# A change to a kernel

A Trainium2 kernel in raw Bass. Each change is traced through the code before it is run; then its result is given, and at the end why.

## The inputs

From the reference program:

~~~python
kernel_name = 'mk_rec_standalone_d1_rec_r8_6f8892'
~~~

The reference program's inputs, by name, type and shape:

~~~text
r_num_feat1: float32 [2048]
r_num_feat2: float32 [2048]
r_score: float32 [2048]
r_user_id: int32 [2048]
r_cand_item_id: int32 [2048]
r_cand_item_cat: int32 [2048]
r_exp_item_id: int32 [2048, 200]
r_exp_item_cat: int32 [2048, 200]
r_ipv_item_id: int32 [2048, 200]
r_ipv_item_cat: int32 [2048, 200]
L0_rec_emb_item_id: float32 [12500, 64]
L0_rec_emb_item_cat: float32 [1000, 32]
L0_rec_emb_user: float32 [12500, 32]
L0_rec_att_w1: float32 [384, 96]
L0_rec_att_b1: float32 [96]
L0_rec_att_w2: float32 [96, 1]
L0_rec_att_b2: float32 [1]
L0_rec_fc1_w: float32 [322, 200]
L0_rec_fc1_b: float32 [200]
L0_rec_bn1_g: float32 [200]
L0_rec_bn1_b: float32 [200]
L0_rec_bn1_m: float32 [200]
L0_rec_bn1_v: float32 [200]
L0_rec_fc2_w: float32 [200, 80]
L0_rec_fc2_b: float32 [80]
L0_rec_bn2_g: float32 [80]
L0_rec_bn2_b: float32 [80]
L0_rec_bn2_m: float32 [80]
L0_rec_bn2_v: float32 [80]
L0_rec_fc3_w: float32 [80, 1]
L0_rec_fc3_b: float32 [1]
~~~

## The kernel

This version passes the check below. Parts that the changes do not touch are left out, as marked.

~~~python
import concourse.bass as bass
from concourse import mybir
from contextlib import ExitStack
B, L = 2048, 200
D_ID, D_CAT, D_USER = 64, 32, 32
D = D_ID + D_CAT
H1, H2 = 200, 80
BN_EPS = 1e-5
P = 128
SEQS = 2
GB = 16
QUARTERS = P // (SEQS * GB)
LQ = L // QUARTERS
SQ = SEQS * QUARTERS
GROUPS = B // GB
ROW = SEQS * L
TB = 4
BATCHES = [(a, min(TB, LQ - a)) for a in range(0, LQ, TB)]
NB = len(BATCHES)
LC = 10
NC = LQ // LC
PARTS = 3
TBLOCK = 2
# ... lines 24 to 38 stand in the diff
NT = 512
def build(nc, feat1, feat2, score, user_id, cand_id, cand_cat, seq_id, seq_cat,
          emb_id, emb_cat, emb_user, att_w1, att_b1, att_w2, att_b2,
          fc1_w, fc1_b, bn1_g, bn1_b, bn1_m, bn1_v, fc2_w, fc2_b, bn2_g, bn2_b, bn2_m, bn2_v,
          fc3_w, fc3_b, out):
    f32, i32 = mybir.dt.float32, mybir.dt.int32
    ALU, ACT, AX = mybir.AluOpType, mybir.ActivationFunctionType, mybir.AxisListType.X
    bf16, f16 = mybir.dt.bfloat16, mybir.dt.float16
# ... lines 47 to 55 stand in the diff
            return ctx.enter_context(nc.sbuf_tensor(name, shape, dt))
        def pb(name, shape):
            return ctx.enter_context(nc.psum_tensor(name, shape, f32))
        def sem(name):
            return ctx.enter_context(nc.semaphore(name))
# ... lines 61 to 67 stand in the diff
        w2 = sb("w2", [D, 1])
        w2_cols = sb("w2_cols", [D, GB // COLS, P // COLS])
        b2 = sb("b2", [P, 1])
        idx_small = sb("idx_small", [P, 3, CH], i32)
        idx_neg = sb("idx_neg", [P, 3, CH])
        idx_wrapped = sb("idx_wrapped", [P, 3, CH])
# ... lines 74 to 97 stand in the diff
        seq_area = sb("seq_area", [P, GB * SQ * LQ])
        seqT = seq_area[0:D, :].rearrange("d (b q l) -> d b q l", b=GB, q=SQ)
        w_row = sb("w_row", [D, GB, D])
        hid = sb("hid", [D, HB, ROW])
        neg_max = sb("neg_max", [P, SEQS])
        exp_sum = sb("exp_sum", [P, SEQS])
# ... lines 104 to 110 stand in the diff
        def behind_seq(lanes, width):
            used[0] += width
            assert used[0] <= GB * SQ * LQ
            return seq_area[0:lanes, used[0] - width:used[0]]
# ... lines 115 to 126 left out
        score_s = sb("score_s", [P, CH])
        fin = sb("fin", [P, 8, CH])
        tp = [pb(f"tp{u}", [P, TB, P]) for u in range(2)]
        hp = [pb(f"hp{u}", [P, 512]) for u in range(2)]
# ... lines 131 to 145 stand in the diff
        table_ready = sem("table_ready")
        cat_spread = [sem(f"cat_spread{u}") for u in range(2)]
        onehot_ready = sem("onehot_ready")
        cat_put = sem("cat_put")
        cat_taken = sem("cat_taken")
# ... lines 151 to 156 stand in the diff
        setup_step = sem("setup_step")
        att_ready = sem("att_ready")
# ... lines 159 to 162 left out
        idx_loaded = [sem(f"idx_loaded{u}") for u in range(2)]
        idx_step = sem("idx_step")
        idx_ready = sem("idx_ready")
        gathered = [[sem(f"gathered{u}_{j}") for j in range(NB)] for u in range(2)]
        tp_put = sem("tp_put")
        tp_taken = sem("tp_taken")
        w_row_ready = sem("w_row_ready")
        hid_put = sem("hid_put")
# ... lines 171 to 178 left out
        lane_w_ready = sem("lane_w_ready")
        chunk_weighted = sem("chunk_weighted")
        chunk_pooled = sem("chunk_pooled")
# ... lines 182 to 196 left out
        block = ctx.enter_context(nc.Block())
        def groups(eng, body):
            for g in range(PEEL):
                body(g, g % 2, g // 2)
            with eng.Fori(PEEL // 2, GROUPS // 2) as t:
                body(2 * t, 0, t)
                body(2 * t + 1, 1, t)
            body(GROUPS, 0, GROUPS // 2)
        @block.sync
        def _(sp):
            def col(v):
                return v.rearrange("(n a) -> n a", a=1)
            sp.dma_start(idx_small[:, 0, :], cand_id.rearrange("(p c) -> p c", c=CH)).then_inc(small_loaded, 16)
# ... lines 210 to 240 stand in the diff
            sp.dma_start(fc3_s[:, :], fc3_w).then_inc(mlp_loaded, 16)
            sp.dma_start(fc3_bias[:, :], fc3_b.rearrange("(a n) -> a n", a=1).to_broadcast([P, 1])).then_inc(mlp_loaded, 16)
            sp.dma_start(score_s[:, :], score.rearrange("(p c) -> p c", c=CH)).then_inc(mlp_loaded, 16)
            for n, v in enumerate((fc1_b, bn1_g, bn1_b, bn1_m, bn1_v)):
                for c in range(2):
# ... lines 246 to 264 stand in the diff
            sp.dma_start(fc1_s[D_USER:D_USER + 2, :], fc1_w[0:2, :]).then_inc(late_loaded, 16)
            sp.dma_start(fc1_s[0:D_USER, :], fc1_w[2:2 + D_USER, :]).then_inc(late_loaded, 16)
            sp.dma_start(fc1_x[:, :, :], fc1_w[2 + D_USER:, :].rearrange("(a p) n -> p a n", p=D)).then_inc(late_loaded, 16)
            sp.dma_start(fc2_s[:, :, :], fc2_w.rearrange("(a p) n -> p a n", p=H1C)).then_inc(late_loaded, 16)
            sp.wait_ge(fin_step, 6)
# ... lines 270 to 274 left out
        def _(pool):
            def gather(dst, table, at):
                return pool.indirect_dma_start(out=dst, out_offset=None, in_=table,
                                               in_offset=bass.IndirectOffsetOnAxis(ap=at, axis=0))
            pool.memset(ident[:, :], 0.0).then_inc(consts_made, 1)
            pool.memset(shift[:, :], 0.0).then_inc(consts_made, 1)
            pool.wait_ge(consts_made, 1)
# ... lines 282 to 294 stand in the diff
                if isinstance(g, int) and g == 1:
                    pool.wait_ge(candT_put, CH // TB)
# ... lines 297 to 302 stand in the diff
                    if chunks > need and not (isinstance(g, int) and g < 2):
# ... lines 304 to 318 stand in the diff
                    pe.wait_ge(candT_taken, k - 1)
                for i in range(TB):
                    last = nc.tensor.transpose(tp[k % 2][0:D, i, :], cand_rows[:, c + i, :], ident[:, :])
                last.then_inc(candT_put, 1)
            pe.wait_ge(att_ready, 1)
# ... lines 324 to 330 left out
            def add_logits(b, k):
                pe.wait_ge(hid_ready, GB * b + COLS * (k + 1))
                if k == 0 and not (isinstance(b, int) and b == 0):
                    pe.wait_ge(logit_ready, b)
                for c in range(COLS):
                    m = P // COLS
                    last = nc.tensor.matmul(lp[c * m:(c + 1) * m, 0:ROW], w2_cols[:, k, :], hid[:, (COLS * k + c) % HB, :],
                                            start=(k == 0), stop=(k == GB // COLS - 1))
                last.then_inc(logit_add, 1)
            def body(g, u, t):
                first = isinstance(g, int) and g == 0
                second = isinstance(g, int) and g == 1
                last_one = isinstance(g, int) and g == GROUPS
                b = g - 1
                if not first:
                    pe.wait_ge(w_row_ready, b + 1)
                    pe.wait_ge(tp_taken, NB * (b + 1))
# ... lines 348 to 355 left out
                def look_up(j):
# ... lines 357 to 361 left out
                    for i in range(n):
                        at = (a + i - OBLOCKS[m][0][0]) * P
                        for c in range(CC):
                            last = nc.tensor.matmul(cp[(u + j) % 2][:, i * PARTS * D_CAT:(i + 1) * PARTS * D_CAT],
# ... lines 366 to 368 left out
                    last.then_inc(cat_put, 1)
                def spread_weights():
# ... lines 371 to 376 stand in the diff
                        last = nc.tensor.matmul(sp_w, shift[:, P - GB * (q + 1):2 * P - GB * (q + 1)],
# ... lines 378 to 385 stand in the diff
                if not last_one:
                    look_up(0)
                if not first:
                    add_logits(b, GB // COLS - 1)
                if not last_one:
# ... lines 391 to 401 stand in the diff
                        tile = tp[(u + j) % 2]
                        pe.wait_ge(gathered[u][j], 16 * n * (t + 1))
                        pe.wait_ge(cat_taken, k + 1)
                        if not (isinstance(g, int) and g == 0 and j < 2):
                            pe.wait_ge(tp_taken, k - 1)
                        for i in range(n):
# ... lines 408 to 413 stand in the diff
                        else:
                            pe.wait_ge(tp_taken, NB * GROUPS)
# ... lines 416 to 423 stand in the diff
            pe.wait_ge(user_taken, CH // TB)
            pe.wait_ge(poolT_ready, GROUPS)
            for k in range(B // NT):
# ... lines 427 to 439 left out
                for c in range(2):
                    last = nc.tensor.matmul(lp[0:H2, :], fc2_s[:, c, :], h1T[:, c, :], start=(c == 0), stop=(c == 1))
                last.then_inc(h2_put, 1)
            pe.wait_ge(h2_ready, B // NT)
            for c in range(CH):
                last = nc.tensor.matmul(sp_m[:, c:c + 1], h2T[:, c::CH], fc3_s[:, :], start=True, stop=True)
# ... lines 446 to 458 stand in the diff
                               bias=b1[:, :]).then_inc(tgt_taken, 1)
            act.wait_ge(tgt_taken, B // NT)
            def body(g, u, t):
                first = isinstance(g, int) and g == 0
                last_one = isinstance(g, int) and g == GROUPS
                b = g - 1
                if not first:
# ... lines 466 to 477 left out
                    for s in range(SEQS):
                        act.activation(prob[:, s, :], prob[:, s, :], ACT.Exp, bias=neg_max[:, s:s + 1],
                                       accum_out=exp_sum[:, s:s + 1]).then_inc(exp_ready, 1)
                def norm_weights():
                    act.wait_ge(inv_ready, b + 1)
                    for s in range(SEQS):
                        last = act.activation(prob[:, s, :], prob[:, s, :], ACT.Copy, scale=inv_sum[:, s:s + 1])
                    last.then_inc(prob_ready, 1)
                def lane_weights():
                    act.wait_ge(spread_put, b + 1)
# ... lines 488 to 493 stand in the diff
                                   ACT.Copy).then_inc(poolT_ready, 1)
                if not last_one:
                    for j, (a, n) in enumerate(BATCHES):
# ... lines 497 to 505 stand in the diff
                        act.wait_ge(tp_put, NB * g + j + 1)
                        if j == 0 and not first:
                            act.wait_ge(hid_put, GB * g)
# ... lines 509 to 521 stand in the diff
            act.activation(bn1_w[:, 1, :], bn1_w[:, 0, :], ACT.Sqrt).then_inc(bn_sqrt, 1)
# ... lines 523 to 537 left out
        def _(dve):
# ... lines 539 to 545 left out
            for n, size in enumerate(sizes):
                last = nc.vector.tensor_scalar(idx_neg[:, n, :], idx_small[:, n, :], 0.0, float(size), ALU.is_lt, ALU.mult)
            link(last)
            link(nc.vector.tensor_tensor(idx_wrapped[:, :, :], idx_small[:, :, :], idx_neg[:, :, :], ALU.add))
# ... lines 550 to 576 stand in the diff
            link(nc.vector.tensor_copy(cat_parts[:, :, 1, :], cat_left[0]))
            link(nc.vector.tensor_tensor(cat_left[1], cat_left[0], cat_parts[:, :, 1, :], ALU.subtract))
            dve.wait_ge(rows_numbered, 1)
# ... lines 580 to 598 stand in the diff
                first = isinstance(g, int) and g == 0
# ... lines 600 to 605 stand in the diff
                    k = NO * g + m
                    if m >= OB:
                        dve.wait_ge(cat_put, NB * g + TBLOCK * (m - OB + 1))
                    elif not first:
                        dve.wait_ge(cat_put, NB * g)
                    lo = OBLOCKS[m][0][0] * P
                    w = sum(n for _, n in OBLOCKS[m]) * P
                    for c in range(halves[0] * CC // 2, (halves[-1] + 1) * CC // 2):
                        last = nc.vector.tensor_scalar(onehot[m % OB][:, c, 0:w], cat_of[u][:, lo:lo + w],
# ... lines 615 to 617 left out
                def take_cat(j):
                    a, n = BATCHES[j]
                    dve.wait_ge(cat_put, NB * g + j + 1)
                    nc.vector.tensor_reduce(rows[u][:, a:a + n, D_ID:D],
                                            cp[(u + j) % 2][:, 0:n * PARTS * D_CAT].rearrange(
                                                "p (l k d) -> p l d k", k=PARTS, d=D_CAT), AX, ALU.add).then_inc(cat_taken, 1)
# ... lines 624 to 645 stand in the diff
                def behind(j):
# ... lines 647 to 654 stand in the diff
                            make_onehot(kind, (n,))
                def finish_pooling(b):
                    dve.wait_ge(chunk_pooled, NC * (b + 1))
# ... lines 658 to 675 left out
                if not first:
                    dve.wait_ge(logit_ready, b + 1)
                    nc.vector.tensor_reduce(neg_max[:, :], prob[:, :, :], AX, ALU.max, negate=True).then_inc(max_ready, 1)
# ... lines 679 to 681 left out
                if not first:
# ... lines 683 to 689 stand in the diff
                        behind(j)
                else:
                    for c in range(NC):
                        weight_chunk(b, v, c)
                        add_chunk(b, c)
                    finish_pooling(b)
            for g in range(PEEL):
                body(g, g % 2, g // 2)
            with dve.Fori(PEEL // 2, GROUPS // 2 - 1) as t:
                body(2 * t, 0, t)
                body(2 * t + 1, 1, t)
            body(GROUPS - 2, 0, GROUPS // 2 - 1)
            body(GROUPS - 1, 1, GROUPS // 2 - 1)
            body(GROUPS, 0, GROUPS // 2)
            dve.wait_ge(mlp_loaded, MLP_LOADS)
            for src, w in ((bn1, bn1_w), (bn2, bn2_w)):
                last = nc.vector.tensor_scalar(w[:, 0, :], src[:, 4, :], BN_EPS, None, ALU.add)
            last.then_inc(bn_step, 1)
# ... lines 708 to 727 left out
def kernel(**inputs):
# ... lines 729 to 731 left out
    def lanes(exp, ipv):
        x = np.stack([np.asarray(exp), np.asarray(ipv)]).reshape(SEQS, GROUPS, GB, QUARTERS, LQ)
        return x.transpose(1, 0, 3, 2, 4).reshape(GROUPS * P, LQ)
# ... lines 735 to 742 stand in the diff
        given[n] = inputs["L0_rec_" + n]
    arrays, args = {}, []
    for n, a in given.items():
# ... lines 746 to 752 left out
~~~

## The check

Each version is built for the chip and then run in the instruction-level simulator with its race detector on. The run must end, and the outputs must be finite and agree with the reference within bounds. A version can fail by a data race, a semaphore race, a deadlock, NaN or inf, wrong values, a read of memory that it has not written, or a refusal by the build. The simulator fills memory that was never written with NaN and refuses most reads of bytes that still belong to an earlier tile.

## Change 1, to the kernel above

~~~diff
--- before.py
+++ after.py
@@ -24,15 +24,21 @@
 OB = 3
 OBLOCKS = [BATCHES[m:m + TBLOCK] for m in range(0, NB, TBLOCK)]
 NO = len(OBLOCKS)
-BEHIND = {1: [(3, 0)], 2: [(3, 1)], 3: [(4, 0), ("p", 0)], 4: [(4, 1), ("p", 1)], 5: [(5, 0), ("w", 0)],
-          6: [(5, 1), ("a", 0)], 7: [(6, 0), ("w", 1)], 8: [(6, 1), ("a", 1)], 9: [("w", 2), ("p", 2)],
-          10: [("a", 2)], 11: [("p", 3)]}
+BEHIND = {1: [(3, 0)], 2: [(3, 1)], 3: [(4, 0), ("p", 0)], 4: [(4, 1), ("p", 1)], 5: [(5, 0), ("s", (0, 1))],
+          6: [(5, 1), ("s", (2, 3))], 7: [(6, 0), ("s", (4, 5)), ("a", 0)], 8: [("c", 0), (6, 1), ("s", (6, 7))],
+          9: [("p", 2), ("s", (8, 9)), ("a", 1)], 10: [("s", (10, 11, 12))], 11: [("p", 3), ("s", (13, 14)), ("a", 2)],
+          12: [("s", (15, 16))]}
+PREPARE = 5
+WEIGHT_AFTER = {5: 0, 7: 1, 9: 2}
+KEY = 1024
+WB = 2
+ROUNDS = -(-LQ // 8)
+SORT_STEPS = 4 + 2 * ROUNDS - 1
 TAIL = 3
 COLS = 4
 HB = 8
 PEEL = 4
 AHEAD = 2
-PIECES = 8
 CH = B // P
 EARLY = 3
 H1C = H1 // 2
@@ -47,9 +53,8 @@
     N_ID, N_CAT, N_USER = emb_id.shape[0], emb_cat.shape[0], emb_user.shape[0]
     CC = -(-N_CAT // P)
     FULL = N_CAT // P
-    assert N_CAT <= 2048
-    PW = B * SQ * LQ // (PIECES * P)
-    cat_fixed = nc.dram_tensor("cat_fixed", (GROUPS, LQ * P), f16, kind="Internal").ap()
+    assert N_CAT <= KEY <= 2048 and N_ID * KEY < 1 << 24
+    cat_turned = nc.dram_tensor("cat_turned", (GROUPS, LQ * P), f16, kind="Internal").ap()
     ctx = ExitStack()
     with ctx:
         def sb(name, shape, dt=f32):
@@ -61,7 +66,7 @@
         ident = sb("ident", [P, P])
         shift = sb("shift", [P, 2 * P - GB])
         gather_lanes = sb("gather_lanes", [P, SEQS * GB])
-        w1_abcd = sb("w1_abcd", [D, 4, D])
+        w_prod = sb("w_prod", [D, D])
         w_seq = sb("w_seq", [D, D])
         w_tgt = sb("w_tgt", [D, D])
         b1 = sb("b1", [D, 1])
@@ -74,24 +79,29 @@
         idx_fixed = sb("idx_fixed", [P, 3, CH], i32)
         candT = sb("candT", [D, B])
         tgtT = sb("tgtT", [D, B])
-        user_rows = sb("user_rows", [P, CH, D_USER])
-        late = sb("late", [P, SEQS * B])
-        poolT = late[0:D, :].rearrange("d (s b) -> d s b", s=SEQS)
-        assert 5 * PW <= SEQS * B
-        cat_raw = [late[:, n * PW:(n + 1) * PW].bitcast(i32) for n in range(2)]
-        cat_neg = late[:, 2 * PW:3 * PW]
-        cat_wrapped = late[:, 3 * PW:4 * PW]
-        cat_ok = [late[:, 4 * PW + n * PW // 2:4 * PW + (n + 1) * PW // 2].bitcast(f16) for n in range(2)]
+        poolT = sb("poolT", [D, SEQS, B])
         table_row = sb("table_row", [P, CC])
         table_row_i = sb("table_row_i", [P, CC], i32)
         cat_parts = sb("cat_parts", [P, CC, PARTS, D_CAT], bf16)
         cat_of = [sb(f"cat_of{u}", [P, LQ * P], f16) for u in range(2)]
         onehot = [sb(f"onehot{n}", [P, CC, TBLOCK * TB * P], bf16) for n in range(OB)]
-        idx_raw = [sb(f"idx_raw{u}", [P, LQ], i32) for u in range(2)]
-        grp_neg = sb("grp_neg", [P, LQ])
-        grp_wrapped = sb("grp_wrapped", [P, LQ])
+        idx_raw = [sb(f"idx_raw{u}", [P, 2, LQ], i32) for u in range(2)]
+        grp_neg = sb("grp_neg", [P, 2, LQ])
+        grp_wrapped = sb("grp_wrapped", [P, 2, LQ])
+        grp_ok = grp_neg
+        keys = [sb("keys0", [P, LQ]), grp_wrapped[:, 0, :]]
+        sorted_keys = sb("sorted_keys", [P, ROUNDS * 8])
+        key_i = sb("key_i", [P, LQ], i32)
+        key_hi = sb("key_hi", [P, LQ], i32)
+        is_other = grp_neg[:, 1, :]
+        cat_lane = sb("cat_lane", [P, LQ])
+        cat16 = sb("cat16", [LQ, P], f16)
+        others = sb("others", [P, 1])
+        steps_needed = [sb(f"steps_needed{u}", [1, 1], i32) for u in range(2)]
+        last_item = sb("last_item", [P, D_ID])
         idx = [sb(f"idx{u}", [P, LQ], i32) for u in range(2)]
         rows = [sb(f"rows{u}", [P, LQ, D]) for u in range(2)]
+        user_rows = rows[0][:, 0:CH, 0:D_USER]
         cand_rows = rows[1][:, 0:CH, :]
         cat_table = rows[1][:, 2 * CH:2 * CH + CC, 0:D_CAT]
         cat_left = [rows[1][:, 2 * CH:2 * CH + CC, (1 + n) * D_CAT:(2 + n) * D_CAT] for n in range(2)]
@@ -104,7 +114,8 @@
         inv_sum = sb("inv_sum", [P, SEQS])
         prob = sb("prob", [P, SEQS, L])
         lane_w = sb("lane_w", [P, LQ])
-        weighted = sb("weighted", [P, LC, D])
+        weighted = [sb(f"weighted{n}", [P, LC, D]) for n in range(WB)]
+        w1_abc = weighted[1][0:D, 0:3, :]
         partial = sb("partial", [P, NC, D])
         pooled = sb("pooled", [P, D])
         used = [0]
@@ -131,15 +142,20 @@
         lp = pb("lp", [P, 512])
         cp = [pb(f"cp{u}", [P, 512]) for u in range(2)]
         misc = pb("misc", [P, 512])
+        turned, lane_counts = misc[0:LQ, P:2 * P], misc[0:1, 2 * P:3 * P]
         sp_w, sp_p, sp_m = misc[:, 0:LQ], misc[0:D, 64:64 + SEQS * GB], misc[:, 96:96 + CH]
         consts_made = sem("consts_made")
         att_loaded = sem("att_loaded")
         mlp_loaded = sem("mlp_loaded")
         small_loaded = sem("small_loaded")
-        cat_raw_loaded = [sem(f"cat_raw_loaded{n}") for n in range(2)]
-        cat_step = sem("cat_step")
-        cat_piece_ready = sem("cat_piece_ready")
-        cat_stored = [sem(f"cat_stored{n}") for n in range(PIECES)]
+        sort_step = sem("sort_step")
+        sorted_ready = sem("sorted_ready")
+        cat_lane_ready = sem("cat_lane_ready")
+        turned_put = sem("turned_put")
+        cat16_ready = sem("cat16_ready")
+        cat_stored = sem("cat_stored")
+        count_ready = sem("count_ready")
+        last_item_loaded = sem("last_item_loaded")
         table_loaded = sem("table_loaded")
         table_cleared = sem("table_cleared")
         rows_numbered = sem("rows_numbered")
@@ -151,6 +167,7 @@
         shift_ready = sem("shift_ready")
         small_fixed = sem("small_fixed")
         small_gathered = sem("small_gathered")
+        user_gathered = sem("user_gathered")
         late_loaded = sem("late_loaded")
         user_put = sem("user_put")
         user_taken = sem("user_taken")
@@ -210,31 +227,27 @@
             sp.dma_start(idx_small[:, 1, :], cand_cat.rearrange("(p c) -> p c", c=CH)).then_inc(small_loaded, 16)
             sp.dma_start(idx_small[:, 2, :], user_id.rearrange("(p c) -> p c", c=CH)).then_inc(small_loaded, 16)
             def load_idx(g, u):
-                sp.dma_start(idx_raw[u][:, :], seq_id[bass.ds(g * P, P), :]).then_inc(idx_loaded[u], 16)
+                sp.dma_start(idx_raw[u][:, 0, :], seq_id[bass.ds(g * P, P), :]).then_inc(idx_loaded[u], 16)
+                sp.dma_start(idx_raw[u][:, 1, :], seq_cat[bass.ds(g * P, P), :]).then_inc(idx_loaded[u], 16)
             def spread_cat(g, u):
-                sp.dma_start(cat_of[u][:, :], cat_fixed[bass.ds(g, 1), :].to_broadcast([P, LQ * P])).then_inc(cat_spread[u], 16)
-            def load_piece(n):
-                if n >= 2:
-                    sp.wait_ge(cat_piece_ready, n - 1)
-                sp.dma_start(cat_raw[n % 2], seq_cat[n * P:(n + 1) * P, :]).then_inc(cat_raw_loaded[n % 2], 16)
-            def store_piece(n):
-                sp.wait_ge(cat_piece_ready, n + 1)
-                k = GROUPS // PIECES
-                sp.dma_start(cat_fixed[n * k:(n + 1) * k, :].rearrange("g (r c) -> (g r) c", c=PW),
-                             cat_ok[n % 2]).then_inc(cat_stored[n], 16)
-            load_piece(0)
+                sp.wait_ge(cat16_ready, g + 1)
+                sp.nop(nofuse=True)
+                sp.dma_start(cat_turned[bass.ds(g, 1), :].rearrange("a (l p) -> (a l) p", p=P), cat16[:, :]).then_inc(cat_stored, 16)
+                sp.wait_ge(cat_stored, 16 * (g + 1))
+                sp.nop(nofuse=True)
+                if not (isinstance(g, int) and g < 2):
+                    sp.wait_ge(onehot_ready, NO * (g - 1))
+                    sp.nop(nofuse=True)
+                sp.dma_start(cat_of[u][:, :], cat_turned[bass.ds(g, 1), :].to_broadcast([P, LQ * P])).then_inc(cat_spread[u], 16)
             load_idx(0, 0)
-            load_piece(1)
             load_idx(1, 1)
             sp.wait_ge(table_cleared, 1)
             sp.dma_start(cat_table[:, 0:FULL, :], emb_cat[0:FULL * P, :].rearrange("(c p) d -> p c d", p=P)).then_inc(table_loaded, 16)
             if N_CAT > FULL * P:
                 sp.dma_start(cat_table[0:N_CAT - FULL * P, FULL, :], emb_cat[FULL * P:, :]).then_inc(table_loaded, 16)
-            store_piece(0)
-            sp.wait_ge(cat_stored[0], 16)
-            spread_cat(0, 0)
-            spread_cat(1, 1)
-            sp.dma_start(w1_abcd[:, :, :], att_w1.rearrange("(a p) n -> p a n", p=D)).then_inc(att_loaded, 16)
+            sp.dma_start(last_item[:, :], emb_id[N_ID - 1:N_ID, :].to_broadcast([P, D_ID])).then_inc(last_item_loaded, 16)
+            sp.dma_start(w1_abc, att_w1[0:3 * D, :].rearrange("(a p) n -> p a n", p=D)).then_inc(att_loaded, 16)
+            sp.dma_start(w_prod[:, :], att_w1[3 * D:, :]).then_inc(att_loaded, 16)
             sp.dma_start(b1[:, :], col(att_b1)).then_inc(att_loaded, 16)
             sp.dma_start(w2[:, :], att_w2).then_inc(att_loaded, 16)
             sp.dma_start(b2[:, :], att_b2.rearrange("(a n) -> a n", a=1).to_broadcast([P, 1])).then_inc(att_loaded, 16)
@@ -246,19 +259,19 @@
                     sp.dma_start(bn1[:, n, c:c + 1], col(v)[c * H1C:(c + 1) * H1C, :]).then_inc(mlp_loaded, 16)
             for n, v in enumerate((fc2_b, bn2_g, bn2_b, bn2_m, bn2_v)):
                 sp.dma_start(bn2[:, n, :], col(v)).then_inc(mlp_loaded, 16)
-            for n in range(2, PIECES):
-                load_piece(n)
-                store_piece(n - 1)
-            store_piece(PIECES - 1)
-            for n in range(1, PIECES):
-                sp.wait_ge(cat_stored[n], 16)
-            with sp.Fori(1, GROUPS // 2) as t:
+            def feed(g, u, more=True):
+                if more:
+                    sp.wait_ge(sorted_ready, g + 1)
+                    sp.nop(nofuse=True)
+                    load_idx(g + 2, u)
+                spread_cat(g, u)
+            for g in range(2):
+                feed(g, g)
+            with sp.Fori(1, GROUPS // 2 - 1) as t:
                 for u in range(2):
-                    g = 2 * t + u
-                    sp.wait_ge(idx_ready, g - 1)
-                    load_idx(g, u)
-                    sp.wait_ge(onehot_ready, NO * (g - 1))
-                    spread_cat(g, u)
+                    feed(2 * t + u, u)
+            for g in range(GROUPS - 2, GROUPS):
+                feed(g, g % 2, more=False)
             sp.wait_ge(hid_put, GB * GROUPS)
             sp.dma_start(smallT[D_USER:D_USER + 1, :], feat1.rearrange("(a n) -> a n", a=1)).then_inc(late_loaded, 16)
             sp.dma_start(smallT[D_USER + 1:D_USER + 2, :], feat2.rearrange("(a n) -> a n", a=1)).then_inc(late_loaded, 16)
@@ -282,13 +295,17 @@
             pool.affine_select(out=ident[:, :], in_=ident[:, :], compare_op=ALU.not_equal, fill=1.0, base=0,
                                pattern=[[-1, P]], channel_multiplier=1).then_inc(consts_made, 1)
             pool.iota(table_row_i[:, :], pattern=[[P, CC]], base=0, channel_multiplier=1).then_inc(rows_numbered, 1)
+            pool.wait_ge(last_item_loaded, 16)
             pool.wait_ge(small_fixed, 1)
             for c in range(CH):
                 gather(cand_rows[:, c, 0:D_ID], emb_id, idx_fixed[:, 0, c:c + 1]).then_inc(small_gathered, 16)
                 gather(cand_rows[:, c, D_ID:D], emb_cat, idx_fixed[:, 1, c:c + 1]).then_inc(small_gathered, 16)
-                gather(user_rows[:, c, :], emb_user, idx_fixed[:, 2, c:c + 1]).then_inc(small_gathered, 16)
             def body(g, u, t):
-                if isinstance(g, int) and g >= GROUPS:
+                if isinstance(g, int) and g == GROUPS:
+                    pool.wait_ge(chunk_pooled, NC * (g - 1))
+                    pool.nop(nofuse=True)
+                    for c in range(CH):
+                        gather(user_rows[:, c, :], emb_user, idx_fixed[:, 2, c:c + 1]).then_inc(user_gathered, 16)
                     return
                 pool.wait_ge(idx_ready, g + 1)
                 pool.nop(nofuse=True)
@@ -297,6 +314,9 @@
                     pool.nop(nofuse=True)
                     pool.wait_ge(table_ready, 1)
                     pool.nop(nofuse=True)
+                pool.wait_ge(count_ready, g + 1)
+                pool.nop(nofuse=True)
+                needed = pool.value_load(steps_needed[u][0:1, 0:1])
                 need = 0
                 for j, (a, n) in enumerate(BATCHES):
                     chunks = (a + n + LC - 1) // LC
@@ -304,15 +324,25 @@
                         pool.wait_ge(chunk_pooled, NC * (g - 2) + chunks)
                         pool.nop(nofuse=True)
                         need = chunks
-                    for l in range(a, a + n):
-                        gather(rows[u][:, l, 0:D_ID], emb_id, idx[u][:, l:l + 1]).then_inc(gathered[u][j], 16)
+                    with pool.If(needed > a):
+                        for l in range(a, a + n):
+                            gather(rows[u][:, l, 0:D_ID], emb_id, idx[u][:, l:l + 1]).then_inc(gathered[u][j], 16)
+                    with pool.Else():
+                        pool.tensor_copy(rows[u][:, a:a + n, 0:D_ID],
+                                         last_item[:, :].unsqueeze(1).to_broadcast([P, n, D_ID])).then_inc(gathered[u][j], 16 * n)
             groups(pool, body)
         @block.tensor
         def _(pe):
+            pe.wait_ge(consts_made, 3)
+            def turn_indices(n):
+                pe.wait_ge(cat_lane_ready, n + 1)
+                pe.nop(nofuse=True)
+                nc.tensor.transpose(turned, cat_lane[:, :], ident[:, :])
+                nc.tensor.transpose(lane_counts, others[:, :], ident[:, :]).then_inc(turned_put, 1)
+            turn_indices(0)
             pe.wait_ge(table_ready, 1)
             pe.wait_ge(shift_ready, 1)
-            pe.wait_ge(consts_made, 3)
-            pe.wait_ge(small_gathered, 16 * 3 * CH)
+            pe.wait_ge(small_gathered, 16 * 2 * CH)
             for c in range(0, CH, TB):
                 k = c // TB
                 if k >= 2:
@@ -371,6 +401,9 @@
                     pe.wait_ge(prob_ready, b + 1)
                     if not second:
                         pe.wait_ge(poolT_ready, g - 1)
+                    else:
+                        pe.wait_ge(cat16_ready, 2)
+                        pe.wait_ge(count_ready, 2)
                     if not (isinstance(b, int) and b == 0):
                         pe.wait_ge(lane_w_ready, b)
                     for q in range(SQ):
@@ -378,8 +411,11 @@
                                                 prob[:, q // QUARTERS, (q % QUARTERS) * LQ:(q % QUARTERS + 1) * LQ],
                                                 start=(q == 0), stop=(q == SQ - 1))
                     last.then_inc(spread_put, 1)
-                def gather_pooled(b):
+                def gather_pooled(b, after_turn=True):
                     pe.wait_ge(pooled_ready, b + 1)
+                    if after_turn:
+                        pe.wait_ge(cat16_ready, b + 3)
+                        pe.wait_ge(count_ready, b + 3)
                     if not (isinstance(b, int) and b == 0):
                         pe.wait_ge(poolT_ready, b)
                     nc.tensor.matmul(sp_p, pooled[:, :], gather_lanes[:, :], start=True, stop=True).then_inc(pool_put, 1)
@@ -391,11 +427,18 @@
                     for j in range(1, AHEAD):
                         look_up(j)
                 if not first and not second:
-                    gather_pooled(g - 2)
+                    gather_pooled(g - 2, after_turn=not last_one)
                 if not last_one:
                     for j, (a, n) in enumerate(BATCHES):
                         if j == EARLY and not first:
                             spread_weights()
+                        if j == PREPARE and not (isinstance(g, int) and g == GROUPS - 1):
+                            if first:
+                                pe.wait_ge(cat16_ready, 1)
+                                pe.wait_ge(count_ready, 1)
+                            else:
+                                pe.wait_ge(lane_w_ready, g)
+                            turn_indices(g + 1)
                         if j + AHEAD < NB:
                             look_up(j + AHEAD)
                         k = NB * g + j
@@ -408,6 +451,8 @@
                             last = nc.tensor.transpose(tile[0:D, i, :], rows[u][:, a + i, :], ident[:, :])
                         last.then_inc(tp_put, 1)
                 else:
+                    spread_weights()
+                    pe.wait_ge(user_gathered, 16 * CH)
                     for k in range(CH // TB):
                         if k >= 2:
                             pe.wait_ge(user_taken, k - 1)
@@ -416,8 +461,7 @@
                         for i in range(TB):
                             last = nc.tensor.transpose(tp[k % 2][0:D_USER, i, :], user_rows[:, k * TB + i, :], ident[:, :])
                         last.then_inc(user_put, 1)
-                    spread_weights()
-                    gather_pooled(b)
+                    gather_pooled(b, after_turn=False)
             groups(pe, body)
             pe.wait_ge(mlp_loaded, MLP_LOADS)
             pe.wait_ge(late_loaded, LATE_LOADS)
@@ -446,13 +490,19 @@
             last.then_inc(y_put, 1)
         @block.scalar
         def _(act):
+            def keep_cats(n):
+                act.wait_ge(turned_put, n + 1)
+                if not (isinstance(n, int) and n == 0):
+                    act.wait_ge(cat_stored, 16 * n)
+                act.activation(cat16[:, :], turned, ACT.Copy).then_inc(cat16_ready, 1)
+            keep_cats(0)
             def take_small(k, dst, w, put, taken):
                 act.wait_ge(put, k + 1)
                 act.activation(dst.rearrange("d (p c) -> d c p", c=CH)[:, k * TB:(k + 1) * TB, :],
                                tp[k % 2][0:w, :, :], ACT.Copy).then_inc(taken, 1)
             for k in range(CH // TB):
                 take_small(k, candT[:, :], D, candT_put, candT_taken)
-            act.wait_ge(att_loaded, 64)
+            act.wait_ge(att_loaded, 80)
             for k in range(B // NT):
                 act.wait_ge(tgt_put, k + 1)
                 act.activation(tgtT[:, k * NT:(k + 1) * NT], hp[k % 2][0:D, :], ACT.Identity,
@@ -488,6 +538,16 @@
                     if not (isinstance(b, int) and b == 0):
                         act.wait_ge(pooled_ready, b)
                     act.activation(lane_w[:, :], sp_w, ACT.Copy).then_inc(lane_w_ready, 1)
+                def weight(b, v, c):
+                    act.wait_ge(lane_w_ready, b + 1)
+                    if c >= WB:
+                        act.wait_ge(chunk_pooled, NC * b + c - WB + 1)
+                    elif not (isinstance(b, int) and b == 0):
+                        act.wait_ge(chunk_pooled, NC * b)
+                    for l in range(LC):
+                        last = act.activation(weighted[c % WB][:, l, :], rows[v][:, c * LC + l, :], ACT.Copy,
+                                              scale=lane_w[:, c * LC + l:c * LC + l + 1])
+                    last.then_inc(chunk_weighted, 1)
                 def keep_pooled(b):
                     act.wait_ge(pool_put, b + 1)
                     act.activation(poolT[:, :, bass.ds(b * GB, GB)], sp_p.rearrange("d (s b) -> d s b", s=SEQS),
@@ -497,9 +557,6 @@
                         if j == 1 and not first:
                             norm_weights()
                         if j == 2 and not (isinstance(g, int) and g < 2):
-                            if isinstance(g, int) and g == 2:
-                                for k in range(PIECES):
-                                    act.wait_ge(cat_stored[k], 16)
                             keep_pooled(g - 2)
                         if j == EARLY and not first:
                             lane_weights()
@@ -509,13 +566,17 @@
                         act.activation(seqT[:, :, :, a:a + n].rearrange("d b q l -> d q b l"),
                                        tp[(u + j) % 2][0:D, 0:n, :].rearrange("d l (q b) -> d q b l", q=SQ),
                                        ACT.Copy).then_inc(tp_taken, 1)
+                        if j == PREPARE and not (isinstance(g, int) and g == GROUPS - 1):
+                            keep_cats(g + 1)
+                        if j in WEIGHT_AFTER and not first:
+                            weight(b, 1 - u, WEIGHT_AFTER[j])
                 else:
                     norm_weights()
                     keep_pooled(g - 2)
+                    lane_weights()
                     act.wait_ge(hid_put, GB * GROUPS)
                     for k in range(CH // TB):
                         take_small(k, smallT[0:D_USER, :], D_USER, user_put, user_taken)
-                    lane_weights()
                     keep_pooled(b)
             groups(act, body)
             act.wait_ge(bn_step, 1)
@@ -550,27 +611,63 @@
             for n, size in enumerate(sizes):
                 last = nc.vector.tensor_scalar(idx_fixed[:, n, :], idx_wrapped[:, n, :], 0.0, float(size - 1), ALU.max, ALU.min)
             last.then_inc(small_fixed, 1)
-            def fix_idx(g, u):
-                dve.wait_ge(idx_loaded[u], 8 * (g - u) + 16)
-                nc.vector.tensor_scalar(grp_neg[:, :], idx_raw[u][:, :], 0.0, float(N_ID), ALU.is_lt, ALU.mult).then_inc(idx_step, 1)
-                dve.wait_ge(idx_step, 2 * g + 1)
-                nc.vector.tensor_tensor(grp_wrapped[:, :], idx_raw[u][:, :], grp_neg[:, :], ALU.add).then_inc(idx_step, 1)
-                dve.wait_ge(idx_step, 2 * g + 2)
-                if not (isinstance(g, int) and g < 2):
-                    dve.wait_ge(tp_put, NB * (g - 1))
-                nc.vector.tensor_scalar(idx[u][:, :], grp_wrapped[:, :], 0.0, float(N_ID - 1), ALU.max, ALU.min).then_inc(idx_ready, 1)
-            fix_idx(0, 0)
-            def fix_piece(n):
-                dve.wait_ge(cat_raw_loaded[n % 2], 16 * (n // 2 + 1))
-                nc.vector.tensor_scalar(cat_neg, cat_raw[n % 2], 0.0, float(N_CAT), ALU.is_lt, ALU.mult).then_inc(cat_step, 1)
-                dve.wait_ge(cat_step, 2 * n + 1)
-                nc.vector.tensor_tensor(cat_wrapped, cat_raw[n % 2], cat_neg, ALU.add).then_inc(cat_step, 1)
-                dve.wait_ge(cat_step, 2 * n + 2)
-                if n >= 2:
-                    dve.wait_ge(cat_stored[n - 2], 16)
-                nc.vector.tensor_scalar(cat_ok[n % 2], cat_wrapped, 0.0, float(N_CAT - 1), ALU.max, ALU.min).then_inc(cat_piece_ready, 1)
+            def sort_step_of(n, u, k):
+                V = nc.vector
+                if k == 0:
+                    dve.wait_ge(idx_loaded[u], 16 * (n - u) + 32)
+                    if not (isinstance(n, int) and n == 0):
+                        dve.wait_ge(idx_ready, n)
+                    for c, size in enumerate((N_ID, N_CAT)):
+                        last = V.tensor_scalar(grp_neg[:, c, :], idx_raw[u][:, c, :], 0.0, float(size), ALU.is_lt, ALU.mult)
+                    last.then_inc(sort_step, 1)
+                    return
+                dve.wait_ge(sort_step, (SORT_STEPS - 1) * n + k)
+                if k >= 4:
+                    dve.nop(nofuse=True)
+                if k == 1:
+                    V.tensor_tensor(grp_wrapped[:, :, :], idx_raw[u][:, :, :], grp_neg[:, :, :], ALU.add).then_inc(sort_step, 1)
+                elif k == 2:
+                    for c, size in enumerate((N_ID, N_CAT)):
+                        last = V.tensor_scalar(grp_ok[:, c, :], grp_wrapped[:, c, :], 0.0, float(size - 1), ALU.max, ALU.min)
+                    last.then_inc(sort_step, 1)
+                elif k == 3:
+                    V.scalar_tensor_tensor(out=keys[0][:, :], in0=grp_ok[:, 0, :], scalar=float(-KEY),
+                                           in1=grp_ok[:, 1, :], op0=ALU.mult, op1=ALU.add).then_inc(sort_step, 1)
+                elif k % 2 == 0:
+                    r = (k - 4) // 2
+                    V.max(sorted_keys[:, 8 * r:8 * r + 8], keys[r % 2][:, :]).then_inc(
+                        sorted_ready if r == ROUNDS - 1 else sort_step, 1)
+                else:
+                    r = (k - 5) // 2
+                    V.match_replace(keys[(r + 1) % 2][:, :], sorted_keys[:, 8 * r:8 * r + 8], keys[r % 2][:, :],
+                                    float(-KEY * N_ID)).then_inc(sort_step, 1)
+            def decode(n, u):
+                V = nc.vector
+                top_key = float((N_ID - 1) * KEY)
+                dve.wait_ge(sorted_ready, n + 1)
+                if not (isinstance(n, int) and n == 0):
+                    dve.wait_ge(turned_put, n)
+                V.tensor_scalar(key_i[:, :], sorted_keys[:, 0:LQ], top_key, None, ALU.add).then_inc(idx_step, 1)
+                V.tensor_scalar(is_other[:, :], sorted_keys[:, 0:LQ], KEY - top_key, 0.0, ALU.is_ge, ALU.add,
+                                accum_out=others[:, :])
+                dve.wait_ge(idx_step, 2 * n + 1)
+                V.tensor_scalar(key_hi[:, :], key_i[:, :], KEY.bit_length() - 1, None, ALU.logical_shift_right).then_inc(idx_step, 1)
+                dve.wait_ge(idx_step, 2 * n + 2)
+                V.scalar_tensor_tensor(out=cat_lane[:, :], in0=key_hi[:, :], scalar=float(-KEY), in1=key_i[:, :],
+                                       op0=ALU.mult, op1=ALU.add).then_inc(cat_lane_ready, 1)
+                if not (isinstance(n, int) and n < 2):
+                    dve.wait_ge(tp_put, NB * (n - 1))
+                V.tensor_scalar(idx[u][:, :], key_hi[:, :], -1.0, float(N_ID - 1), ALU.mult, ALU.add).then_inc(idx_ready, 1)
+            def count_steps(n, u):
+                dve.wait_ge(turned_put, n + 1)
+                nc.vector.tensor_reduce(steps_needed[u][:, :], lane_counts, AX, ALU.max).then_inc(count_ready, 1)
             nc.vector.memset(cat_table[:, :, :], 0.0).then_inc(table_cleared, 1)
-            fix_piece(0)
+            for k in range(SORT_STEPS):
+                sort_step_of(0, 0, k)
+            decode(0, 0)
+            for k in range(SORT_STEPS):
+                sort_step_of(1, 1, k)
+            count_steps(0, 0)
             dve.wait_ge(table_loaded, 16 * (1 + (N_CAT > FULL * P)))
             link(nc.vector.tensor_copy(cat_parts[:, :, 0, :], cat_table[:, :, :]))
             link(nc.vector.tensor_tensor(cat_left[0], cat_table[:, :, :], cat_parts[:, :, 0, :], ALU.subtract))
@@ -580,19 +677,17 @@
             nc.vector.tensor_copy(table_row[:, :], table_row_i[:, :])
             nc.vector.tensor_copy(cat_parts[:, :, 2, :], cat_left[1]).then_inc(table_ready, 1)
             dve.wait_ge(table_ready, 1)
-            for n in range(1, PIECES):
-                fix_piece(n)
-            dve.wait_ge(att_loaded, 64)
+            dve.wait_ge(att_loaded, 80)
             link(nc.vector.memset(w2_cols[:, :, :], 0.0))
             nc.vector.tensor_copy(w2_cols[:, :, :].rearrange("d a b -> d (a b)")[:, 0::P // COLS + 1],
                                   w2[:, :].to_broadcast([D, GB // COLS]))
-            nc.vector.tensor_tensor(w_seq[:, :], w1_abcd[:, 0, :], w1_abcd[:, 2, :], ALU.add)
+            nc.vector.tensor_tensor(w_seq[:, :], w1_abc[:, 0, :], w1_abc[:, 2, :], ALU.add)
             dve.wait_ge(consts_made, 3)
             nc.vector.tensor_reduce(gather_lanes[:, :].rearrange("p (s b) -> p s b", s=SEQS),
                                     ident[:, :].rearrange("p (s q b) -> p s b q", s=SEQS, q=QUARTERS), AX, ALU.add)
             nc.vector.tensor_copy(shift[:, P - GB:P].rearrange("p (k c) -> p k c", c=COLS),
                                   ident[:, :].rearrange("p (c k) -> p k c", c=COLS)[:, 0:GB // COLS, :]).then_inc(shift_ready, 1)
-            nc.vector.tensor_tensor(w_tgt[:, :], w1_abcd[:, 1, :], w1_abcd[:, 2, :], ALU.subtract).then_inc(att_ready, 1)
+            nc.vector.tensor_tensor(w_tgt[:, :], w1_abc[:, 1, :], w1_abc[:, 2, :], ALU.subtract).then_inc(att_ready, 1)
             dve.wait_ge(att_ready, 1)
             dve.wait_ge(candT_taken, CH // TB)
             def body(g, u, t):
@@ -600,6 +695,7 @@
                 last_one = isinstance(g, int) and g == GROUPS
                 b = g - 1
                 v = 1 - u
+                more_to_sort = not (isinstance(g, int) and g >= GROUPS - 2)
                 def make_onehot(m, halves=(0, 1)):
                     if m == 0:
                         dve.wait_ge(cat_spread[u], 16 * (t + 1))
@@ -624,22 +720,24 @@
                 def weight_chunk(b, v, c):
                     if c == 0:
                         dve.wait_ge(lane_w_ready, b + 1)
-                    if not (isinstance(b, int) and b == 0 and c == 0):
-                        dve.wait_ge(chunk_pooled, NC * b + c)
+                    if c >= WB:
+                        dve.wait_ge(chunk_pooled, NC * b + c - WB + 1)
+                    elif not (isinstance(b, int) and b == 0):
+                        dve.wait_ge(chunk_pooled, NC * b)
                     ls = slice(c * LC, (c + 1) * LC)
-                    nc.vector.tensor_tensor(weighted[:, :, :], rows[v][:, ls, :],
+                    nc.vector.tensor_tensor(weighted[c % WB][:, :, :], rows[v][:, ls, :],
                                             lane_w[:, ls].unsqueeze(2).to_broadcast([P, LC, D]),
                                             ALU.mult).then_inc(chunk_weighted, 1)
                 def add_chunk(b, c):
                     dve.wait_ge(chunk_weighted, NC * b + c + 1)
-                    nc.vector.tensor_reduce(partial[:, c, :], weighted[:, :, :].rearrange("p l d -> p d l"), AX,
+                    nc.vector.tensor_reduce(partial[:, c, :], weighted[c % WB][:, :, :].rearrange("p l d -> p d l"), AX,
                                             ALU.add).then_inc(chunk_pooled, 1)
                 def make_right_sides(quarter):
                     if quarter == 0 and not first:
                         dve.wait_ge(hid_put, GB * g)
                     for i in range(quarter * GB // 4, (quarter + 1) * GB // 4):
                         last = nc.vector.scalar_tensor_tensor(
-                            out=w_row[:, i, :], in0=w1_abcd[:, 3, :], scalar=candT[:, bass.ds(g * GB + i, 1)],
+                            out=w_row[:, i, :], in0=w_prod[:, :], scalar=candT[:, bass.ds(g * GB + i, 1)],
                             in1=w_seq[:, :], op0=ALU.mult, op1=ALU.add)
                     if quarter == 3:
                         last.then_inc(w_row_ready, 1)
@@ -647,8 +745,11 @@
                     for kind, n in BEHIND.get(j, []):
                         if kind == "p":
                             make_right_sides(n)
-                        elif kind == "w" and not first:
-                            weight_chunk(b, v, n)
+                        elif kind == "s" and more_to_sort:
+                            for k in n:
+                                sort_step_of(g + 2, u, k)
+                        elif kind == "c" and not (isinstance(g, int) and g == GROUPS - 1):
+                            count_steps(g + 1, v)
                         elif kind == "a" and not first:
                             add_chunk(b, n)
                         elif isinstance(kind, int):
@@ -683,7 +784,7 @@
                     dve.wait_ge(exp_ready, SEQS * (b + 1))
                     nc.vector.reciprocal(inv_sum[:, :], exp_sum[:, :]).then_inc(inv_ready, 1)
                 if not last_one and not (isinstance(g, int) and g == GROUPS - 1):
-                    fix_idx(g + 1, v)
+                    decode(g + 1, v)
                 if not last_one:
                     for j in range(AHEAD + 1, NB):
                         take_cat(j)
@@ -735,8 +836,7 @@
     nc = bacc.Bacc("TRN2", target_bir_lowering=False, num_devices=1)
     given = {n: inputs[n] for n in ("r_num_feat1", "r_num_feat2", "r_score", "r_user_id", "r_cand_item_id", "r_cand_item_cat")}
     given["seq_item_id"] = lanes(inputs["r_exp_item_id"], inputs["r_ipv_item_id"])
-    cats = lanes(inputs["r_exp_item_cat"], inputs["r_ipv_item_cat"]).reshape(GROUPS, P, LQ).transpose(0, 2, 1)
-    given["seq_item_cat"] = cats.reshape(PIECES * P, -1)
+    given["seq_item_cat"] = lanes(inputs["r_exp_item_cat"], inputs["r_ipv_item_cat"])
     for n in ("emb_item_id", "emb_item_cat", "emb_user", "att_w1", "att_b1", "att_w2", "att_b2",
               "fc1_w", "fc1_b", "bn1_g", "bn1_b", "bn1_m", "bn1_v",
               "fc2_w", "fc2_b", "bn2_g", "bn2_b", "bn2_m", "bn2_v", "fc3_w", "fc3_b"):
~~~

### Trace

**Step 1, the diff in order.**
- Constants: `BEHIND` drops "w", gains "s" and "c"; `PREPARE`, `WEIGHT_AFTER`, `KEY`, `WB`, `ROUNDS`, `SORT_STEPS` are new.
- Memory: `cat_turned` replaces `cat_fixed`. `late`, its piece buffers and `w1_abcd` go. Sort buffers, `cat16`, `steps_needed`, `last_item` and a second `weighted` arrive. `user_rows` aliases `rows[0]`, and `w1_abc` aliases `weighted[1]`.
- PSUM bank `misc` gains `turned` and `lane_counts`.
- Semaphores for sort, turn, store, count and user gather.
- Sync: two index loads per group, then `feed`.
- Pool: `value_load`, `If`/`Else` with a copy; users gathered last.
- PE: `turn_indices`, moved waits, moved `spread_weights`.
- ACT: `keep_cats`, `weight`. DVE: `sort_step_of`, `decode`, `count_steps`.
- Host: plain lanes for categories.

**Step 2, sort counts.** LQ = 50, so `ROUNDS` = 7 and `SORT_STEPS` = 17, k = 0..16. Steps 0..15 add one to `sort_step` and k = 16 adds one to `sorted_ready`. The wait `(SORT_STEPS - 1) * n + k` gives 16n + k: group 0 reaches 16, and group 1 then waits for 17 at k = 1. `BEHIND` covers s 0..16 exactly. `idx_loaded[u]` waits for 32 at n = 0 and 64 at n = 2, which is both DMAs of every load so far. The counts agree.

**Step 3, key arithmetic.** A key is cat − 1024·id, exact below 2^24 by the assert. `key_i` = (N_ID−1−id)·1024 + cat, and the shift by 10 gives N_ID−1−id. `cat_lane` is then cat and `idx` is id. `is_other` tests key ≥ −(N_ID−2)·1024, true exactly when id ≤ N_ID−2. Descending keys put the last item at the end, so `needed > a` being false means batch a holds only that item. Ids and cats move together, and the printed softmax and pooling are sums over positions.

**Step 4, aliased sort buffers.** `keys[1]` is `grp_wrapped[:, 0, :]`, last read as indices at k = 2 and first overwritten at k = 5. Could sorting g+2 overwrite `sorted_keys` before `decode(g+1)` reads it? Step k = 0 waits `idx_ready, n` with n = g+2, the last increment of `decode(g+1)`. That closes it.

**Step 5, weighting on two engines.** ACT makes chunks 0, 1 and 2. For c < 2 it waits `chunk_pooled, NC * b`; for c = 2 it waits 5b+1, so `weighted[0]` is free. DVE's `add_chunk(b, 2)` waits `chunk_weighted` 5b+3. A later DVE chunk 3 waits `chunk_pooled` 5b+2, and its increment follows ACT's three. The tail calls for chunks 3 and 4 are in omitted lines. `w1_abc` is read before `att_ready`, long before ACT first writes `weighted[1]` in g = 1. `att_loaded` has five DMAs, 80.

**Step 6, the `misc` bank.** PE writes `turned` and `lane_counts`; ACT reads the first and DVE the second. At g = 0 PE waits `cat16_ready, 1` and `count_ready, 1` before turning again; g = 1 waits for 2 in `spread_weights`; from g = 2 `gather_pooled(g - 2)` waits g+1 on both. `lane_w_ready, g` covers the read of `sp_w`. PE writes are therefore fenced. ACT's `keep_cats` and DVE's `count_steps` both follow `turned_put` and neither waits for the other, and the Trainium skill's PSUM page says even two reads of one bank and quadrant collide on the chip. This stays a possible conflict: DVE reads only at j = 8, or in setup after sorting group 1, while ACT reads much earlier.

**Step 7, Pool and Sync.** `value_load` follows `count_ready, g + 1`. `steps_needed[u]` is overwritten two groups later, after DVE has waited on logits that depend on the old group's gathers. Both branches add 16·n to `gathered[u][j]`. The copy reads `last_item` after `last_item_loaded, 16`, and shares the gathers' `chunk_pooled` guard. `user_rows` in `rows[0]` waits `NC * (GROUPS - 1)` = 635, when group 126 is pooled. `feed` peels its last two groups, and `cat_of` reuse waits for `onehot_ready`.

**Step 8, space.** Growth is about 6.2 KB against some 3.2 KB freed. CC comes from the table shape and the omitted allocations are unknown, so no total can be formed.

**Step 9, who turns indices, and for which n?** DVE calls `decode(0, 0)` in setup, then `decode(g + 1, v)` under `not (isinstance(g, int) and g == GROUPS - 1)`. DVE has its own loop, ending at `GROUPS // 2 - 1`, with `body(GROUPS - 2, ...)` and `body(GROUPS - 1, ...)` called on Python integers. The exclusion works there: n = 0..127, so `cat_lane_ready` ends at 128.

PE has the same test: `if j == PREPARE and not (isinstance(g, int) and g == GROUPS - 1)`. PE, however, runs `groups(pe, body)`, which the diff leaves alone:
`with eng.Fori(PEEL // 2, GROUPS // 2) as t:` then `body(2 * t + 1, 1, t)`.
GROUPS is 128. Integer calls are g = 0, 1, 2, 3 and 128. The loop takes t = 2..63, hence g = 4..127. Is the bound exclusive? The old Sync loop `Fori(1, GROUPS // 2)` loaded groups 2..127, and `body(GROUPS, ...)` follows this loop separately, so it is.

Group 127 is therefore a loop expression on PE, never a Python integer, and the exclusion cannot act.

**Step 10, the last loop trip.** At t = 63, u = 1, j = 5, PE passes `lane_w_ready, g` = 127 and enters `turn_indices(g + 1)` with n = 128. It executes `pe.wait_ge(cat_lane_ready, n + 1)`, which needs 129. Only `decode` increments that semaphore, 128 times in all. PE stops before the transposes of batch 5. ACT in the same trip then waits at j = 5 for `tp_put`, and DVE later waits for look-ups PE never issues. ACT has the same flaw of its own: `keep_cats(128)` would wait `turned_put` 129. Nothing supplies either count.

**Step 11, remaining end code.** The moved `spread_weights`, user transposes and `gather_pooled(b, after_turn=False)` in `body(GROUPS)` lie after the stall and are never reached.

**Step 12, weighing.** The wait for 129 is certain on every schedule. The unordered ACT and DVE reads of `misc` could come first if read pairs are flagged, but that is only possible. The forecast is a hang in the last group, because PE and ACT do not peel group 127 while their guards assume it is an integer.

Verdict before the run: it deadlocks (chance of passing: 4 in 100).

### Result

The version failed with a data race.

~~~text
PsumBankConflict: PSUM bank conflict (core 0): DVE READ(misc) and the earlier Activation READ(misc) both use PSUM bank 7, partitions 0-31, and nothing orders them: the earlier instruction is Activation instruction #1 and engine DVE is only synchronized with Activation instructions through #0.
Prior Instruction I-5624 : ACT Activation wait:S[turned_put]>=1 out=[dt.float16@cat16_set:[[128, 50], [1, 128]]] in=[dt.float32@misc_set+128:[[512, 50], [1, 128]], 0, 1, 0] func=ActivationFunctionType.Copy  update:S[cat16_ready]++1
Current Instruction I-6837 : DVE TensorReduce wait:S[turned_put]>=1 out=[dt.int32@steps_needed0_set:[[1, 1], [1, 1]]] in=[dt.float32@misc_set+256:[[512, 1], [1, 128]]] op=AluOpType.max axis=AxisListType.X  update:S[count_ready]++1
~~~

## Trying a fix

Step 6 found this fault: `keep_cats(0)` (ACT, `misc_set+128`) and `count_steps` (DVE, `misc_set+256`) both wait only `turned_put` 1 and read bank 7, partitions 0-31. A repair must order the DVE read behind `cat16_ready`. Step 10's hang also needs group 127 peeled for PE and ACT.

~~~diff
--- before.py
+++ after.py
@@ -216,7 +216,9 @@
             for g in range(PEEL):
                 body(g, g % 2, g // 2)
-            with eng.Fori(PEEL // 2, GROUPS // 2) as t:
+            with eng.Fori(PEEL // 2, GROUPS // 2 - 1) as t:
                 body(2 * t, 0, t)
                 body(2 * t + 1, 1, t)
+            body(GROUPS - 2, 0, GROUPS // 2 - 1)
+            body(GROUPS - 1, 1, GROUPS // 2 - 1)
             body(GROUPS, 0, GROUPS // 2)
         @block.sync
@@ -660,5 +662,5 @@
                 V.tensor_scalar(idx[u][:, :], key_hi[:, :], -1.0, float(N_ID - 1), ALU.mult, ALU.add).then_inc(idx_ready, 1)
             def count_steps(n, u):
-                dve.wait_ge(turned_put, n + 1)
+                dve.wait_ge(cat16_ready, n + 1)
                 nc.vector.tensor_reduce(steps_needed[u][:, :], lane_counts, AX, ALU.max).then_inc(count_ready, 1)
             nc.vector.memset(cat_table[:, :, :], 0.0).then_inc(table_cleared, 1)
~~~

`cat16_ready` n + 1 puts each DVE count behind the ACT read, and through it behind `turned_put`. PE's `count_ready` waits order the later ACT reads. ACT reaches `keep_cats(g + 1)` at j = 5 without needing DVE's j = 8, so no cycle appears. Integer groups 126 and 127 end the turns at 128. The left-out tail, Pool's two further unrolled bodies and the numerical sorting path remain the risks. Chance of passing: 77 in 100.

The patched version stopped with an error in the simulator.

~~~text
RuntimeError: Attempt to update semaphore #156 gathered1_5 but it's being used by a software dma
~~~

### A second try, on top of the first

The run shows the first fault gone: no conflict on bank 7 is reported, and another fault that it hid now shows. Whether the peeled group 127 is reached remains unseen. `gathered1_5` is `gathered[1][5]`. In `with pool.If(needed > a)`, the indirect gathers of batch 5 add 16 each to it, n in all. In `pool.Else()`, `pool.tensor_copy` adds `16 * n` to the same semaphore as a compute update. The simulator refuses that once a software DMA uses the semaphore. The change added the copy, and the slip holds for every u and j. PE waits for `16 * n * (t + 1)` without knowing the branch, so a separate semaphore would leave it no fixed count. The repair must fill the rows from `last_item` by software DMAs that add the same n times 16.

~~~diff
--- before.py
+++ after.py
@@ -331,6 +331,6 @@
                             gather(rows[u][:, l, 0:D_ID], emb_id, idx[u][:, l:l + 1]).then_inc(gathered[u][j], 16)
                     with pool.Else():
-                        pool.tensor_copy(rows[u][:, a:a + n, 0:D_ID],
-                                         last_item[:, :].unsqueeze(1).to_broadcast([P, n, D_ID])).then_inc(gathered[u][j], 16 * n)
+                        for l in range(a, a + n):
+                            pool.dma_start(rows[u][:, l, 0:D_ID], last_item[:, :]).then_inc(gathered[u][j], 16)
             groups(pool, body)
         @block.tensor
~~~

Both branches now issue n software DMAs from Pool, so only such DMAs update `gathered[u][j]`, and each branch still adds 16 * n. The copies still read the on-chip `last_item`, behind `last_item_loaded`, and keep the `chunk_pooled` guard on `rows`. The risks are a rule against plain and indirect DMAs sharing a semaphore, and faults in later groups or the tail that the stop at `gathered1_5` kept from showing. Chance of passing: 77 in 100.

The patched version passed the check.

The run bears out the bank order, the peel and the DMA refill in the simulator; the patched version was not run on a chip. Each "must" in the tries names only one repair: a separate bank would also end the bank conflict, and gathering in both branches would also leave only software DMAs on `gathered[u][j]`. The bank order, the peeled group 127 and the DMAs each cure a fault, though no run tested the peel alone. Given up are the single `pool.tensor_copy` per batch, for n software DMAs, and some overlap of the DVE count with ACT's read. Pool thus issues 50 software DMAs for the rows of every group, as before the change; in the second branch their source differs. `groups` also peels Pool, whose body has no such guard.

## Why change 1 failed

Two engines must not access one PSUM bank and quadrant unordered: the Trainium skill's PSUM page counts reads against reads and disjoint columns too. Before the change the printed group loop let only ACT read `misc`. A chip is exposed: that page measured colliding reads raising `PSUM_COLLISION` and returning wrong data. Whether these two would overlap in time was not run.

The second fault has its own rule: a semaphore in use by a software DMA takes no compute update in the simulator, and the skill's DMA page says to dedicate a semaphore to DMA. Before the change only gathers raised `gathered[u][j]`.

The trace in hindsight. Step 6 found the exact pair and the exact rule, then set them aside: "This stays a possible conflict: DVE reads only at j = 8, or in setup after sorting group 1, while ACT reads much earlier." It took a gap in time for an order. The sort steps wait on index loads, `idx_ready` and `sort_step`, none raised by ACT's read, so in setup no printed wait joins the two.

Step 12 then ranked the pair as merely possible. A missing order is the same on every schedule, and this pair sits in setup, long before group 127.

Step 7 counted `gathered[u][j]` rightly, 16·n in both branches, but did not ask what kind of instruction adds it. One branch uses software DMAs and the other a compute copy, which the first try's run refused.

The hang of steps 9 and 10 recounts correctly: 128 increments against a wait for 129. No run showed it, since the only run of a version that had it stopped at the bank conflict. The patched version lacks it, because `groups` now calls groups 126, 127 and 128 as integers.

Step 8's sums hold: with the 384 bytes of `w_prod` set against `w1_abcd`, the printed lines give 6,188 bytes per partition added and 3,200 freed.

To carry over. When a change lets two engines access one PSUM bank, reads included, look for an order between every two accesses that share a quadrant; a wait that both have in common, disjoint columns, read-only access or intervening work do not supply it. When two branches raise one semaphore, compare the kind of instruction that raises it as well as the count.
